# Front of the attention kernel: deferring the last projection block's stores to later blocks, and adding filler matmuls on TensorE around the bound check

A Trainium2 kernel in raw Bass, reviewed for correctness before it was run.

## The reference

~~~python
import numpy as np
import jax
import jax.numpy as jnp
def _softmax(x, axis=-1):
    return jax.nn.softmax(x, axis=axis)
def _gelu(x):
    return jax.nn.gelu(x, approximate=True)
def _silu(x):
    return jax.nn.silu(x)
def _sigmoid(x):
    return jax.nn.sigmoid(x)
def _layernorm(x, axis=-1, eps=1e-05):
    m = jnp.mean(x, axis=axis, keepdims=True)
    v = jnp.var(x, axis=axis, keepdims=True)
    return (x - m) / jnp.sqrt(v + eps)
def _scatter_add(tgt, idx, src, axis=0):
    return tgt.at[idx].add(src)
def _segment_sum(src, seg, n):
    return jax.ops.segment_sum(src, seg, n)
kernel_name = 'mk_seq_postln_d1_jaxref_r4_0c6e3d'
def setup_inputs(seed: int=0):
    np.random.seed(seed)
    _w = jnp.asarray
    def _L0_attn_setup():
        import jax, jax.numpy as jnp
        import numpy as np
        import math
        DIM = 256
        HEADS = 16
        HEAD_DIM = DIM // HEADS
        B, N = (1, 1024)
        key = jax.random.key(seed)
        k1, k2, k3, k4 = jax.random.split(key, 4)
        content = jax.random.normal(k1, (B, N, DIM), dtype=jnp.float32)
        Wq = jnp.eye(DIM, dtype=jnp.float32) + 0.02 * jax.random.normal(k2, (DIM, DIM), dtype=jnp.float32)
        Wk = jnp.eye(DIM, dtype=jnp.float32) + 0.02 * jax.random.normal(k3, (DIM, DIM), dtype=jnp.float32)
        Wv = jnp.eye(DIM, dtype=jnp.float32) + 0.02 * jax.random.normal(k4, (DIM, DIM), dtype=jnp.float32)
        return {'content': content, 'Wq': Wq, 'Wk': Wk, 'Wv': Wv}
    _L0_attn_in = _L0_attn_setup()
    def _L0_ffn_setup():
        import jax, jax.numpy as jnp
        import numpy as np
        import math
        DMODEL = 256
        DFF = 1024
        NUM_EXPERTS = 8
        TOPK = 2
        CAP_FACTOR = 1.25
        EPS = 1.1920929e-07
        def _trunc_normal(key, shape, fan_in, scale=1.0):
            std = scale * (1.0 / fan_in) ** 0.5
            return jax.random.truncated_normal(key, -2.0, 2.0, shape, jnp.float32) * std
        key = jax.random.key(seed)
        ks = jax.random.split(key, 5)
        return {'x': jax.random.normal(ks[0], (2, 512, DMODEL), jnp.float32), 'router_weight': _trunc_normal(ks[1], (NUM_EXPERTS, DMODEL), DMODEL), 'ff_pre_act_weight': _trunc_normal(ks[2], (NUM_EXPERTS, DFF, DMODEL), DMODEL), 'gate_weight': _trunc_normal(ks[3], (NUM_EXPERTS, DFF, DMODEL), DMODEL), 'ff_post_act_weight': _trunc_normal(ks[4], (NUM_EXPERTS, DMODEL, DFF), DFF)}
    _L0_ffn_in = _L0_ffn_setup()
    _d = {'L0_attn_content': _L0_attn_in['content'], 'L0_attn_Wq': _L0_attn_in['Wq'], 'L0_attn_Wk': _L0_attn_in['Wk'], 'L0_attn_Wv': _L0_attn_in['Wv'], 'L0_ffn_router_weight': _L0_ffn_in['router_weight'], 'L0_ffn_ff_pre_act_weight': _L0_ffn_in['ff_pre_act_weight'], 'L0_ffn_gate_weight': _L0_ffn_in['gate_weight'], 'L0_ffn_ff_post_act_weight': _L0_ffn_in['ff_post_act_weight']}
    _x0 = _d['L0_attn_content']
    _d['L0_attn_content'] = jax.random.normal(jax.random.fold_in(jax.random.key(seed), 1), (2, 2048, 256), dtype=_x0.dtype)
    del _x0
    return _d
def reference(L0_attn_content, L0_attn_Wq, L0_attn_Wk, L0_attn_Wv, L0_ffn_router_weight, L0_ffn_ff_pre_act_weight, L0_ffn_gate_weight, L0_ffn_ff_post_act_weight):
    def _L0_attn_ref(content, Wq, Wk, Wv):
        import jax, jax.numpy as jnp
        import numpy as np
        import math
        DIM = 256
        HEADS = 16
        HEAD_DIM = DIM // HEADS
        B, N = (1, 1024)
        b, n, d = content.shape
        Q = (content @ Wq).reshape(b, n, HEADS, HEAD_DIM)
        K = (content @ Wk).reshape(b, n, HEADS, HEAD_DIM)
        V = (content @ Wv).reshape(b, n, HEADS, HEAD_DIM)
        scores = jnp.einsum('bqhd,bkhd->bhqk', Q, K) / math.sqrt(HEAD_DIM)
        alpha = jax.nn.softmax(scores, axis=-1)
        causal = jnp.tril(jnp.ones((n, n), dtype=bool))
        alpha = jnp.where(causal, alpha, jnp.zeros((), dtype=alpha.dtype))
        Y = jnp.einsum('bhqk,bkhd->bqhd', alpha, V).reshape(b, n, d)
        return Y
    def _L0_ffn_ref(x, router_weight, ff_pre_act_weight, gate_weight, ff_post_act_weight):
        import jax, jax.numpy as jnp
        import numpy as np
        import math
        DMODEL = 256
        DFF = 1024
        NUM_EXPERTS = 8
        TOPK = 2
        CAP_FACTOR = 1.25
        EPS = 1.1920929e-07
        def _trunc_normal(key, shape, fan_in, scale=1.0):
            std = scale * (1.0 / fan_in) ** 0.5
            return jax.random.truncated_normal(key, -2.0, 2.0, shape, jnp.float32) * std
        orig_shape = x.shape
        h = x.reshape(-1, DMODEL)
        T = h.shape[0]
        logits = jnp.einsum('th,eh->te', h, router_weight)
        probs = jax.nn.softmax(logits.astype(jnp.float32), axis=-1)
        topk_probs, selected = jax.lax.top_k(probs, TOPK)
        topk_probs = topk_probs / jnp.maximum(topk_probs.sum(-1, keepdims=True), EPS)
        flat_tokens = jnp.repeat(jnp.arange(T), TOPK)
        flat_experts = selected.reshape(-1)
        flat_weights = topk_probs.reshape(-1)
        A = T * TOPK
        capacity = max(1, math.ceil(CAP_FACTOR * A / NUM_EXPERTS))
        weight_order = jnp.argsort(-flat_weights, stable=True)
        grouped_order = jnp.argsort(flat_experts[weight_order], stable=True)
        sort_order = weight_order[grouped_order]
        se = flat_experts[sort_order]
        st = flat_tokens[sort_order]
        sw = flat_weights[sort_order]
        counts = jnp.bincount(se, length=NUM_EXPERTS)
        offsets = jnp.cumsum(counts) - counts
        slot = jnp.arange(A) - offsets[se]
        keep = slot < capacity
        sw = jnp.where(keep, sw, 0.0)
        token_wsum = jnp.zeros(T, jnp.float32).at[st].add(sw)
        kept_w = sw / jnp.maximum(token_wsum[st], EPS)
        FC = NUM_EXPERTS * capacity
        dispatch = jnp.where(keep, se * capacity + slot, FC)
        expert_inputs = jnp.zeros((FC + 1, DMODEL), x.dtype).at[dispatch].set(h[st])
        expert_inputs = expert_inputs[:FC].reshape(NUM_EXPERTS, capacity, DMODEL)
        pre = jnp.einsum('ech,edh->ecd', expert_inputs, ff_pre_act_weight)
        gate = jnp.einsum('ech,edh->ecd', expert_inputs, gate_weight)
        expert_out = jnp.einsum('ecd,ehd->ech', pre * jax.nn.silu(gate), ff_post_act_weight)
        eo_flat = jnp.concatenate([expert_out.reshape(FC, DMODEL), jnp.zeros((1, DMODEL), x.dtype)], axis=0)
        updates = eo_flat[dispatch] * kept_w.astype(x.dtype)[:, None]
        out = jnp.zeros((T, DMODEL), x.dtype).at[st].add(updates)
        return out.reshape(orig_shape)
    x = L0_attn_content
    x = _layernorm(x + _L0_attn_ref(x, L0_attn_Wq, L0_attn_Wk, L0_attn_Wv), axis=-1)
    x = _layernorm(x + _L0_ffn_ref(x, L0_ffn_router_weight, L0_ffn_ff_pre_act_weight, L0_ffn_gate_weight, L0_ffn_ff_post_act_weight), axis=-1)
    return x
_drawn_inputs = setup_inputs
def setup_inputs(seed=0):
    import zlib
    import numpy as np
    out = dict(_drawn_inputs(seed))
    spreads = {}
    factors = {}
    for name, (base, spread) in spreads.items():
        noise = np.random.default_rng([zlib.crc32(name.encode()), seed]).standard_normal(out[name].shape)
        drawn = base * np.exp(spread * noise) if base else spread * noise
        out[name] = jnp.asarray(drawn.astype(out[name].dtype))
    for name, factor in factors.items():
        out[name] = (out[name] * factor).astype(out[name].dtype)
    return out
~~~

## The kernel before

This version passed the check below.

Parts that the change does not touch are left out, as marked.

~~~python
import concourse.bass as bass
from concourse import mybir
from contextlib import ExitStack
FP32 = mybir.dt.float32
BF16 = mybir.dt.bfloat16
FP32R = mybir.dt.float32r
I32 = mybir.dt.int32
U32 = mybir.dt.uint32
ALU = mybir.AluOpType
ACT = mybir.ActivationFunctionType
AX = mybir.AxisListType
P = 128
B, N, D = 2, 2048, 256
H, HD = 16, 16
T = B * N
NH = B * H
DC = D // P
TT = T // P
NT = N // P
BLK = 512
E, TOPK, F = 8, 2, 1024
FC = F // P
CAP = 1280
CT = CAP // P
GA = 512
GC = CAP - 2 * GA
NA, NC = GA // P, GC // P
NSLOT = E * CT
OHP = 8
LN_EPS = 1e-5
MOE_EPS = 1.1920929e-07
TAU_BITS = 30
BOUND_MAX = 30.0
KSPAN = 3 * BLK
NG = N // BLK
D_AT = (0, 512, 1024, 896)
def key_tiles():
    diag = [[(g, 4 * g + r, D_AT[r], BLK - P * r) for r in range(4)] for g in range(NG)]
    full = [(g, j) for g in range(NG) for j in range(4 * g)]
    off = [[(g, j, BLK * n, BLK) for n, (g, j) in enumerate(full[3 * f:3 * f + 3])] for f in range(8)]
    return [diag[0], off[0], off[1], diag[1], off[2], off[3], diag[2], off[4], off[5], diag[3], off[6], off[7]]
def query_tiles():
    pieces = []
    for i in range(NT - 1):
        lo, left = P * (i + 1), N - P * (i + 1)
        if left > KSPAN:
            pieces.append((i, lo, KSPAN, i))
            pieces.append((i, lo + KSPAN, left - KSPAN, NT + i))
        else:
            pieces.append((i, lo, left, i))
    tiles = []
    for i, lo, w, col in sorted(pieces, key=lambda x: -x[2]):
        for t in tiles:
            if sum(x[3] for x in t) + w <= KSPAN:
                t.append((i, sum(x[3] for x in t), lo, w, col))
                break
        else:
            tiles.append([(i, 0, lo, w, col)])
    return tiles
KT = key_tiles()
QT = query_tiles()
NK, NQ = len(KT), len(QT)
GH = 4
NGP = NH // GH
GPB = H // GH
VW = GH * (HD + 1)
VCOLS = NT * VW + 16
PIECE = 256
KEYS_THEN_QUERIES = (3, 4, 3) * 4
def score_slots():
    keys = [("K", m, h) for m in range(NK) for h in range(GH)]
    queries = [("Q", m, h) for h in range(GH) for m in range(NQ)]
    slots = []
    for many in KEYS_THEN_QUERIES:
        slots += [keys.pop(0) for _ in range(GH)] + [queries.pop(0) for _ in range(many)]
    assert not keys and not queries
    return slots
SLOTS = score_slots()
NS = len(SLOTS)
AT = {slot: t for t, slot in enumerate(SLOTS)}
QUERIES = [(m, h) for kind, m, h in SLOTS if kind == "Q"]
NQS = len(QUERIES)
DIAG = [0, 3, 6, 9]
S_RING, P_RING, O_RING, X_RING = 2, 2 * GH, 2, 3
# ... lines 85 to 96 left out
PIECES_OF = [pv_pieces(m) for m in range(NK)]
PV_AT = ((6, 7, 8, 9, 10), (13, 15, 16, 17, 18, 19), (20, 21, 22, 23, 24, 25), (27, 28, 29, 30, 31), (34, 36, 37, 38, 39, 40),
         (42, 43, 44, 45, 46, 47), (49, 50, 51, 52, 53), (56, 58, 59, 60, 61, 62), (64, 65, 66, 67, 68, 69), (71, 72, 73, 74, 75),
         (78, 79, 80, 81, 82, 83), (86, 87, 88, 89, 90, 91))
HIDE_AT = ((11, 12), (32, 33), (54, 55), (76, 77))
TURN_AT = (14, 35, 57, 93)
# ... lines 103 to 126 left out
AFTER, OPENS = products_after()
DVE_ORDER = ((1, "sum", 38, 0), (1, "sum", 39, 0), (0, "mask", 0, 0), (0, "mask", 0, 1), (0, "mask", 0, 2), (1, "take", 3, 0), (0, "mask", 0, 3),
# ... lines 129 to 161 left out
def program(nc, x_tok, x_T, wq, wk, wv, wr_T, w1_T, wg_T, w2_T, out):
    ctx = ExitStack()
    with ctx:
        def sem(name):
            return ctx.enter_context(nc.semaphore(name))
        def sb(stack, name, shape, dt=FP32):
            return stack.enter_context(nc.sbuf_tensor(name, shape, dt))
        def ps(stack, name, shape, dt=FP32):
            return stack.enter_context(nc.psum_tensor(name, shape, dt))
        split_dram = nc.dram_tensor("split_dram", (2, 3, NH * HD, N), BF16).ap()
        shift_dram = nc.dram_tensor("shift_dram", (2, NH, N), BF16).ap()
        v_dram = nc.dram_tensor("v_dram", (NGP, P, NT * VW), FP32).ap()
        h_dram = nc.dram_tensor("h_dram", (T, D), FP32).ap()
        acc_dram = nc.dram_tensor("acc_dram", (T, D), FP32).ap()
# ... lines 176 to 198 left out
        KR = 6 * HD
        AQ = ((0, 3), (1, 2), (2, 1))
        AK = ((0, 3), (3, 2), (5, 1))
        KS = KR + 2
        Q_DMAS, K_DMAS = 6, 6
        A_DMAS = Q_DMAS + K_DMAS
# ... lines 205 to 209 left out
        def load_queries(sp, aq, gg, done):
            for s, (part, times) in enumerate(AQ):
                for r in range(times):
                    at = (0, 3, 5)[s] + r
                    sp.dma_start(aq[at * HD:(at + 1) * HD, :, :], heads_of(split_dram[0, part], gg)).then_inc(done, 16)
        def load_keys(sp, ak, gg, ats, done):
            for at, k in ats:
                for part in range(k):
                    sp.dma_start(ak[(at + part) * HD:(at + part + 1) * HD, :, :], heads_of(split_dram[1, part], gg)).then_inc(done, 16)
        def load_columns(sp, aq, ak, heads, cols, done):
            for s, (part, times) in enumerate(AQ):
                for r in range(times):
                    at = (0, 3, 5)[s] + r
                    sp.dma_start(aq[at * HD:(at + 1) * HD, heads, cols], heads_of(split_dram[0, part], 0)[:, heads, cols]).then_inc(done, 16)
            for at, k in AK:
                for part in range(k):
                    sp.dma_start(ak[(at + part) * HD:(at + part + 1) * HD, heads, cols], heads_of(split_dram[1, part], 0)[:, heads, cols]).then_inc(done, 16)
        def load_shifts(sp, aq, gg, done):
            sp.dma_start(aq[KR:KS, :, :], shift_dram[:, gg * GH:(gg + 1) * GH, :]).then_inc(done, 16)
        def load_values(sp, v4, gg, done):
            sp.dma_start(v4[:, 0:NT * VW], v_dram[gg]).then_inc(done, 16)
        def load_one_head(sp, n, done):
            for s, (part, times) in enumerate(AQ):
                for r in range(times):
                    at = (0, 3, 5)[s] + r
                    sp.dma_start(aq0[at * HD:(at + 1) * HD, 0, :], split_dram[0, part, bass.ds(n * HD, HD), :]).then_inc(done, 16)
            for at, k in AK:
                sp.dma_start(ak0[at * HD:(at + k) * HD, 0, :], split_dram[1, 0:k, bass.ds(n * HD, HD), :]).then_inc(done, 16)
        ONE_DMAS = 6 + 3
        NB = T // BLK
        U = 2 * DC
        XR = 4
# ... lines 242 to 252 left out
        with ExitStack() as st, nc.Block() as block:
            xT = sb(st, "xT", [P, XR, DC, BLK])
            w_in = sb(st, "w_in", [P, 3, DC, D])
            w = [sb(st, f"w_{s}", [P, 3, DC, D], FP32R) for s in ("hi", "lo")]
            x = [sb(st, f"x_{s}", [P, 2, DC, BLK], FP32R) for s in ("hi", "lo")]
            PAIRS = ((0, 0), (1, 0), (0, 1))
            parts = sb(st, "parts", [P, 3, U, N], BF16)
            rest = sb(st, "rest", [P, 2, BLK])
            sq = sb(st, "sq", [P, U, BLK], BF16)
            vst = sb(st, "vst", [P, NB // B, GPB, 4, VW])
            qn = sb(st, "qn", [H, N])
            k8 = sb(st, "k8", [H, 1])
            kn = sb(st, "kn", [H, NB // B])
            qm = sb(st, "qm", [H, NB // B])
            kmax = sb(st, "kmax", [H, 1])
            qmax = sb(st, "qmax", [H, 1])
            none = sb(st, "none", [H, N], BF16)
            topb = sb(st, "topb", [H, B])
            top = sb(st, "top", [H, 1])
            topr = sb(st, "topr", [1, 1])
            proj = ps(st, "proj", [P, U, BLK])
            norm = ps(st, "norm", [P, 2, BLK])
            vps = ps(st, "vps", [P, 2, 2, D])
            @block.gpsimd
            def _(pool):
                pool.memset(ident[:], 0.0).then_inc(consts_ready, 1)
                pool.memset(ones[:], 1.0).then_inc(consts_ready, 1)
                pool.memset(one_head[:], 1.0).then_inc(consts_ready, 1)
                pool.memset(after[:], -1.0).then_inc(consts_ready, 1)
                pool.wait_ge(consts_ready, 4)
                pool.affine_select(out=ident[:], in_=ident[:], compare_op=ALU.not_equal, fill=1.0, base=0,
                                   pattern=[[-1, P]], channel_multiplier=1).then_inc(consts_ready, 1)
                pool.affine_select(out=before[:], in_=ones[:], compare_op=ALU.is_gt, fill=0.0, base=0,
                                   pattern=[[1, P]], channel_multiplier=-1).then_inc(consts_ready, 1)
                pool.affine_select(out=after[:], in_=after[:], compare_op=ALU.is_gt, fill=0.0, base=0,
                                   pattern=[[0, 4], [-1, P]], channel_multiplier=1).then_inc(consts_ready, 1)
                pool.affine_select(out=one_head[:], in_=one_head[:], compare_op=ALU.is_ge, fill=0.0, base=0,
                                   pattern=[[P, DC], [-HD, H]], channel_multiplier=1).then_inc(consts_ready, 1)
                pool.wait_ge(consts_ready, 8)
                pool.affine_select(out=one_head[:], in_=one_head[:], compare_op=ALU.is_ge, fill=0.0, base=HD - 1,
                                   pattern=[[-P, DC], [HD, H]], channel_multiplier=-1).then_inc(consts_ready, 1)
                pool.wait_ge(consts_ready, 9)
# ... lines 295 to 297 left out
                pool.wait_ge(none_ready, 2)
                pool.memset(vst[:].rearrange("p s g t (h c) -> p (s g t h) c", c=HD + 1)[:, :, HD:HD + 1], 1.0).then_inc(none_ready, 1)
                pool.memset(v4_0[:, NT * VW:VCOLS], 0.0).then_inc(none_ready, 1)
            @block.sync
            def _(sp):
                xT_view = x_T.rearrange("(c p) t -> p c t", p=P)
                def load_x(n):
                    sp.dma_start(xT[:, n % XR], xT_view[:, :, n * BLK:(n + 1) * BLK]).then_inc(xT_loaded[n % XR], 16)
                def load_w(m):
                    sp.dma_start(w_in[:, m], (wq, wk, wv)[m].rearrange("(c p) n -> p c n", p=P)).then_inc(w_loaded[m], 16)
# ... lines 308 to 318 left out
                for h in range(1, GH):
                    sp.dma_start(ak0[KR:KS, h, :], ak0[KR:KS, 0, :]).then_inc(minus_loaded, 16)
                for n in range(NB):
                    if n + XR < NB:
                        sp.wait_ge(x_split, DC * (n + 1))
                        load_x(n + XR)
                    if n == NG:
                        for k in range(NG):
                            sp.wait_ge(parts_stored[k], 16 * 7)
                        sp.wait_ge(none_stored, 16 * B)
                        sp.wait_ge(shift_stored[0], 16)
                    if n == NG:
                        load_columns(sp, aq0, ak0, slice(0, 1), slice(0, N), a_loaded[0])
                    if n == NG + 1:
                        load_shifts(sp, aq0, 0, a_loaded[0])
                        load_columns(sp, aq0, ak0, slice(1, GH), slice(0, BLK), a_loaded[0])
                    if n == NG + 2:
                        load_values(sp, v4_0, 0, v_loaded[0])
                    b, cols = n // NG, slice(n % NG * BLK, (n % NG + 1) * BLK)
                    for i in range(2):
                        sp.wait_ge(proj_split, U + U * n + DC * (i + 1))
                        for s in range(3):
                            sp.dma_start(split_dram[i, s, b * D:(b + 1) * D, cols].rearrange("(c p) t -> p c t", p=P),
                                         parts[:, s, DC * i:DC * (i + 1), cols]).then_inc(parts_stored[n % NG], 16)
                    sp.wait_ge(v_read, 4 + 4 * (n + 1))
                    at = n % NG * 4 * VW
                    sp.dma_start(v_dram[b * GPB:(b + 1) * GPB, :, at:at + 4 * VW].rearrange("g p c -> p g c"),
                                 vst[:, n % NG].rearrange("p g t c -> p g (t c)")).then_inc(parts_stored[n % NG], 16)
                    if n == NG - 1:
                        sp.wait_ge(shift_ready, 1)
                        sp.dma_start(shift_dram[0, 0:H, :], shift[:, 0, :]).then_inc(shift_stored[0], 16)
            @block.tensor
            def _(pe):
                pe.sem_inc(norm_ready, 1)
                pe.wait_ge(consts_ready, 9)
                def project(n):
                    pe.wait_ge(x_split, DC * (n + 1))
                    for u in range(U):
                        pe.wait_ge(w_split, u // DC + 1)
                        pe.wait_ge(proj_read, n * U + u + 1)
                        for c in range(DC):
                            for a, b in PAIRS:
                                last = nc.tensor.matmul(proj[:, u, :], w[a][:, u // DC, c, (u % DC) * P:(u % DC + 1) * P], x[b][:, n % 2, c, :],
                                                        start=(c == 0 and (a, b) == PAIRS[0]), stop=(c == DC - 1 and (a, b) == PAIRS[-1]))
                        last.then_inc(proj_ready, 1)
                def project_values(n, tiles):
                    pe.wait_ge(w_split, 3)
                    for t in tiles:
                        pe.wait_ge(v_read, 4 * n + 2 * (t // 2) + 2)
                        for c in range(DC):
                            for a, b in PAIRS:
                                last = nc.tensor.matmul(vps[:, t // 2, t % 2, :], x[a][:, n % 2, c, t * P:(t + 1) * P], w[b][:, 2, c, :],
                                                        start=(c == 0 and (a, b) == PAIRS[0]), stop=(c == DC - 1 and (a, b) == PAIRS[-1]))
                        last.then_inc(v_ready, 1)
                def norms(n):
                    pe.wait_ge(sq_ready, U * (n + 1))
                    pe.wait_ge(norm_read, 3 * n + 3)
                    for u in range(U):
                        last = nc.tensor.matmul(norm[0:H, u // DC, :], one_head[:, u % DC, :], sq[:, u, :],
                                                start=(u % DC == 0), stop=(u % DC == DC - 1))
                    last.then_inc(norm_ready, 1)
                for n in range(NB - 1):
                    project(n)
                    project_values(n, range(4))
                    norms(n)
                project(NB - 1)
                project_values(NB - 1, range(2))
                norms(NB - 1)
                project_values(NB - 1, range(2, 4))
                pe.wait_ge(top_ready, 1)
                nc.tensor.matmul(proj[0:1, 0, 0:H], top[:], ident[0:H, 0:H], start=True, stop=True).then_inc(top_row, 1)
            @block.scalar
            def _(act):
                act.sem_inc(v_read, 4)
                def split_w(m):
                    act.wait_ge(w_loaded[m], 16)
                    nc.scalar.activation(w[0][:, m], w_in[:, m], ACT.Copy).then_inc(w_hi, 1)
                def split_x(n):
                    act.wait_ge(xT_loaded[n % XR], n // XR * 16 + 16)
                    for c in range(DC):
                        nc.scalar.activation(x[0][:, n % 2, c, :], xT[:, n % XR, c, :], ACT.Copy).then_inc(x_hi, 1)
                def one_block(b, i, j):
                    if b * NB // B + 2 * i + j + 1 < NB:
                        split_x(b * NB // B + 2 * i + j + 1)
                    if b > 0:
                        act.wait_ge(parts_stored[2 * i + j], 16 * 7)
                    act.wait_ge(norm_ready, i * 2 + (b * (NB // B) + j + 1))
                    cols = bass.ds(i * (2 * BLK) + j * BLK, BLK)
                    for u in range(U + 1):
                        at = i * (2 * U) + (b * (U * NB // B) + j * U + u)
                        if u < U:
                            act.wait_ge(proj_ready, at + 1)
                            nc.scalar.activation(sq[:, u, :], proj[:, u, :], ACT.Square).then_inc(sq_ready, 1)
                            nc.scalar.activation(parts[:, 0, u, cols], proj[:, u, :], ACT.Copy).then_inc(hi_ready, 1)
                        if u >= 1:
                            act.wait_ge(proj_read, at + U)
                            nc.scalar.activation(parts[:, 1, u - 1, cols], rest[:, (u - 1) % 2, :], ACT.Copy).then_inc(mid_ready, 1)
                    if (b, i, j) == (0, 0, 0):
                        act.wait_ge(none_ready, 4)
                    for t in range(4):
                        act.wait_ge(v_ready, i * 8 + (b * (4 * NB // B) + 4 * j + 2 * (t // 2) + 2))
                        nc.scalar.activation(vst[:, bass.ds(i * 2 + j, 1), :, t, :].rearrange("p o g (h c) -> p (o g) h c", c=HD + 1)[:, :, :, 0:HD],
                                             vps[:, t // 2, t % 2, :].rearrange("p (g h d) -> p g h d", g=GPB, h=GH),
                                             ACT.Copy).then_inc(v_read, 1)
                split_w(0)
                split_x(0)
                split_w(1)
                split_w(2)
                for n in range(NB):
                    one_block(n // (NB // B), n % (NB // B) // 2, n % 2)
                act.wait_ge(norm_read, 3 * NB + 3 - 1)
                act.wait_ge(k8_ready, 1)
                nc.scalar.activation(shift[:, 1, 0:N - BLK], qn[:, 0:N - BLK], ACT.Identity, bias=k8[:], scale=0.125).then_inc(shift_ready, 1)
            @block.vector
            def _(dve):
# ... lines 434 to 443 left out
                def one_block(b, i, j):
# ... lines 445 to 447 left out
                    for u in range(U + 1):
                        at = i * (2 * U) + (b * (U * NB // B) + j * U + u)
                        if u < U:
                            dve.wait_ge(hi_ready, at + 1)
                            dve.wait_ge(proj_split, at + U - 1)
                            nc.vector.tensor_tensor(rest[:, u % 2, :], proj[:, u, :], hi[u], ALU.subtract).then_inc(proj_read, 1)
                        if u >= 1:
                            dve.wait_ge(mid_ready, at)
                            nc.vector.tensor_tensor(lo[u - 1], rest[:, (u - 1) % 2, :], mid[u - 1], ALU.subtract).then_inc(proj_split, 1)
                    dve.wait_ge(norm_ready, i * 2 + (b * (NB // B) + j + 2))
                    nc.vector.tensor_reduce(qm[:, bass.ds(i * 2 + j, 1)], norm[0:H, 0, :], AX.X, ALU.max).then_inc(norm_read, 1)
                    nc.vector.tensor_reduce(kn[:, bass.ds(i * 2 + j, 1)], norm[0:H, 1, :], AX.X, ALU.max).then_inc(norm_read, 1)
                    if not (b == B - 1 and i == (NB // B - 1) // 2 and j == 1):
                        copy_norms(bass.ds(i * (2 * BLK) + j * BLK, BLK))
                def copy_norms(cols):
                    nc.vector.tensor_copy(qn[:, cols], norm[0:H, 0, :]).then_inc(norm_read, 1)
                def bound_batch(b):
                    dve.wait_ge(norm_read, (b + 1) * (3 * NB // B) + 3 - b)
                    nc.vector.tensor_reduce(kmax[:], kn[:], AX.X, ALU.max).then_inc(dve1, 1)
                    nc.vector.tensor_reduce(qmax[:], qm[:], AX.X, ALU.max).then_inc(dve1, 1)
# ... lines 468 to 485 left out
                nc.vector.tensor_reduce(topr[:], proj[0:1, 0, 0:H], AX.X, ALU.max).then_inc(dve1, 1)
                dve.wait_ge(dve1, 3 * B + 1)
                nc.vector.tensor_scalar(flag[0:1, 0:1], topr[:], BOUND_MAX, None, ALU.is_gt).then_inc(flag_ready, 1)
                nc.vector.tensor_scalar(shift[:, 1, N - BLK:N], norm[0:H, 0, :], kmax[:], 0.125, ALU.add, ALU.mult).then_inc(shift_ready, 1)
        g_loaded, g_link, g_scores, g_read = sem("g_loaded"), sem("g_link"), sem("g_scores"), sem("g_read")
        g_max, g_row, g_row_sb, g_stored, g_over = sem("g_max"), sem("g_row"), sem("g_row_sb"), sem("g_stored"), sem("g_over")
        g_again = sem("g_again")
        with ExitStack() as st, nc.Block() as block:
            s_all = ps(st, "s_all", [P, N])
            m_ps = ps(st, "m_ps", [P, BLK])
            m_sb = sb(st, "m_sb", [P, NT])
            m_32 = sb(st, "m_32", [NT, P])
            m_row = sb(st, "m_row", [NT, 2, P], BF16)
            @block.sync
            def _(sp):
                sp.wait_ge(flag_ready, 1)
                loose = sp.value_load(flag[0:1, 0:1], min_val=0, max_val=1)
                with sp.If(loose > 0):
                    for n in range(NG):
                        sp.wait_ge(parts_stored[n], 16 * 7 * B)
                    sp.wait_ge(none_stored, 16 * B)
                    for b in range(B):
                        sp.wait_ge(shift_stored[b], 16)
                    sp.wait_ge(a_loaded[0], 16 * (2 * A_DMAS + 1))
                    with sp.Fori(0, NH) as n:
                        load_one_head(sp, n, g_loaded)
                        sp.wait_ge(g_row_sb, n * 1 + 1)
                        for s in range(2):
                            sp.dma_start(shift_dram[s, bass.ds(n, 1), :].rearrange("o (t q) -> (o t) q", q=P),
                                         m_row[:, s, :]).then_inc(g_stored, 16)
                        sp.wait_ge(g_stored, n * 32 + 32)
                        sp.sem_inc(g_over, 1)
                    load_queries(sp, aq0, 0, g_again)
                    load_keys(sp, ak0, 0, AK, g_again)
                    load_shifts(sp, aq0, 0, g_again)
                    sp.wait_ge(g_again, 16 * (A_DMAS + 1))
            @block.scalar
            def _(act):
                act.wait_ge(shift_ready, 1 + 2)
                act.dma_start(shift_dram[0, H:NH, :], shift[:, 1, :]).then_inc(shift_stored[1], 16)
            @block.tensor
            def _(pe):
                pe.wait_ge(flag_ready, 1)
                loose = pe.value_load(flag[0:1, 0:1], min_val=0, max_val=1)
                with pe.If(loose > 0):
                    with pe.Fori(0, NH) as n:
                        pe.wait_ge(g_loaded, n * (16 * ONE_DMAS) + 16 * ONE_DMAS)
                        for i in range(NT):
                            pe.wait_ge(g_read, n * NT + i + 1)
                            for k in range(NG):
                                last = nc.tensor.matmul(s_all[:, k * BLK:(k + 1) * BLK], aq0[0:KR, 0, i * P:(i + 1) * P],
                                                        ak0[0:KR, 0, k * BLK:(k + 1) * BLK], start=True, stop=True)
                            last.then_inc(g_scores, 1)
                        pe.wait_ge(g_read, n * NT + NT + 1)
                        nc.tensor.matmul(m_ps[0:NT, 0:P], m_sb[:], ident[:], start=True, stop=True).then_inc(g_row, 1)
            @block.vector
            def _(dve):
                dve.wait_ge(flag_ready, 1)
                loose = dve.value_load(flag[0:1, 0:1], min_val=0, max_val=1)
                with dve.If(loose > 0):
                    dve.sem_inc(g_read, 1)
                    with dve.Fori(0, NH) as n:
                        for i in range(NT):
                            dve.wait_ge(g_scores, n * NT + i + 1)
                            nc.vector.tensor_reduce(m_sb[:, i:i + 1], s_all[:], AX.X, ALU.max).then_inc(g_read, 1)
                        dve.wait_ge(g_row, n * 1 + 1)
                        nc.vector.tensor_scalar(m_32[:], m_ps[0:NT, 0:P], 0.25, None, ALU.mult).then_inc(g_link, 1)
                        dve.wait_ge(g_link, n * 2 + 1)
                        nc.vector.tensor_copy(m_row[:, 0, :], m_32[:]).then_inc(g_link, 1)
# ... lines 555 to 562 left out
        stats = ctx.enter_context(nc.sbuf_tensor("stats", [P, TT, 6], FP32, side="right"))
        x_sb = ctx.enter_context(nc.sbuf_tensor("x_sb", [P, TT, D], FP32, side="right"))
        x_at = nc.sbuf_top
        with ExitStack() as st, nc.Block() as block:
            probs = sb(st, "probs", [P, P_RING, KSPAN])
            probs_at = nc.sbuf_base - 4 * P_RING * KSPAN
            expq = sb(st, "expq", [P, X_RING, KSPAN])
            aq = [aq0, sb(st, "aq1", [P, GH, N], BF16)]
            ak = [ak0, sb(st, "ak1", [P, GH, N], BF16)]
            v4 = [v4_0, sb(st, "v4_1", [P, VCOLS])]
            hidden = sb(st, "hidden", [P, GH, 4, P])
            o_sb = sb(st, "o_sb", [P, O_RING, BLK])
            num = sb(st, "num", [P, NT, GH, HD + 1])
            attn = sb(st, "attn", [P, NT, GH * HD])
            sums = sb(st, "sums", [P, 2, NT + 3, GH])
            den = sb(st, "den", [P, NT, GH])
            inv = sb(st, "inv", [P, NT, GH])
            scores = [ps(st, f"scores{j}", [P, KSPAN]) for j in range(S_RING)]
            o_ps = [ps(st, f"o_ps{j}", [P, BLK]) for j in range(O_RING)]
            @block.sync
            def _(sp):
                load_columns(sp, aq[0], ak[0], slice(1, GH), slice(BLK, N), a_loaded[1])
                for n in range(NG):
                    sp.wait_ge(parts_stored[n], 16 * 7 * B)
                sp.wait_ge(minus_loaded, 16 * (GH - 1))
                sp.dma_start(ak[1][KR:KS, :, :], ak[0][KR:KS, :, :]).then_inc(minus_loaded, 16)
                sp.wait_ge(a_loaded[1], 16 * A_DMAS)
                load_queries(sp, aq[1], 1, a_loaded[1])
                load_keys(sp, ak[1], 1, AK, a_loaded[1])
                load_shifts(sp, aq[1], 1, a_loaded[1])
                load_values(sp, v4[1], 1, v_loaded[1])
                sp.dma_start(x_sb[:], x_tok.rearrange("(t p) d -> p t d", p=P)).then_inc(x_loaded, 16)
                sp.wait_ge(shift_stored[1], 16)
                for gg in range(2, NGP):
                    sp.wait_ge(scores_ready, (gg - 1) * NS)
                    load_queries(sp, aq[gg % 2], gg, a_loaded[gg % 2])
                    load_keys(sp, ak[gg % 2], gg, AK, a_loaded[gg % 2])
                    load_shifts(sp, aq[gg % 2], gg, a_loaded[gg % 2])
                    sp.wait_ge(pv_done, (gg - 1) * NK)
                    load_values(sp, v4[gg % 2], gg, v_loaded[gg % 2])
# ... lines 603 to 605 left out
            def _(pool):
                pool.wait_ge(parts_stored[NG - 1], 16 * 7 * B)
                pool.memset(sums[:], 0.0).then_inc(fills_ready, 1)
                pool.memset(v4[1][:, NT * VW:VCOLS], 0.0).then_inc(fills_ready, 1)
                pool.wait_ge(x_loaded, 16)
                for gg in range(NGP - 1):
                    pool.wait_ge(group_done, gg + 1)
                    b, at = gg // GPB, gg % GPB * GH * HD
                    cols = x_sb[:, b * NT:(b + 1) * NT, at:at + GH * HD]
                    nc.gpsimd.tensor_tensor(cols, cols, attn[:], ALU.add).then_inc(attn_added, 1)
            @block.tensor
            def _(pe):
# ... lines 618 to 667 left out
                WORK = {"pv": products, "hide": hide, "turn": turn}
# ... lines 669 to 684 left out
            def _(act):
                for gg in range(NGP):
                    for t, (kind, m, h) in enumerate(SLOTS):
# ... lines 688 to 696 left out
                        else:
# ... lines 698 to 700 left out
                            if n == 0:
                                for k in range(NG):
                                    act.wait_ge(parts_stored[k], 16 * 7 * B)
                            w = sum(u[3] for u in QT[m])
                            dst = expq[:, n % X_RING, 0:w]
                        nc.scalar.activation(dst, src[:, 0:w], ACT.Exp, scale=HD ** -0.5).then_inc(exp_done, 1)
            @block.vector
            def _(dve):
                LINKS = 3
                def mask(gg, g, h):
# ... lines 711 to 716 left out
                    fourth = tile[:, D_AT[3]:D_AT[3] + P]
                    nc.vector.tensor_tensor(hidden[:, h, 0:3, :], three, after[:, 0:3, :], ALU.mult).then_inc(hidden_ready, 1)
                    nc.vector.tensor_tensor(hidden[:, h, 3, :], fourth, after[:, 3, :], ALU.mult).then_inc(hidden_ready, 1)
                def sum_up(gg, n, _):
                    m, h = QUERIES[n]
                    at = gg * NQS + n
                    if at == 0:
                        dve.wait_ge(fills_ready, 2)
                        dve.wait_ge(parts_stored[NG - 1], 16 * 7 * B)
                    dve.wait_ge(exp_done, gg * NS + AT["Q", m, h] + 1)
                    for q, lo, _, w, col in QT[m]:
# ... lines 728 to 754 left out
                WORK = {"mask": mask, "sum": sum_up, "take": take, "gather": gather, "final": finish}
                for n in range(NG - 1):
                    dve.wait_ge(parts_stored[n], 16 * 7 * B)
                measured = 0
                for gg in range(NGP):
                    for back, work, x, i in DVE_ORDER:
                        if 0 <= gg - back < NGP:
                            WORK[work](gg - back, x, i)
                        if gg > GPB and work == "sum" and x % 5 == 4 and measured < NT:
                            if measured == 0:
                                dve.wait_ge(attn_added, GPB)
                            nc.vector.bn_stats(stats[:, measured, :], x_sb[:, measured, :]).then_inc(st_ready, 1)
                            measured += 1
# ... lines 768 to 775 left out
                cols = x_sb[:, NT:TT, (GPB - 1) * GH * HD:GPB * GH * HD]
                nc.vector.tensor_tensor(cols, cols, attn[:], ALU.add).then_inc(attn_added, 1)
        att.close()
        dve4, dve5 = sem("dve4"), sem("dve5")
# ... lines 780 to 788 left out
        GT = 4
        GB = NT // GT
        NGR = B * GB
        PIECES = [(k, part) for part in range(TT // OHP) for k in range(TOPK)]
        NP = len(PIECES)
# ... lines 794 to 806 left out
        LD = 8
        BY_ACT, BY_DVE, BY_POOL = 2, 4, 2
        LAST_TILES = ((0, 1), (2, 3))
        Y_AT = list(range(TT, TT + NA)) + list(range(TT + NA + NC, TT + 2 * NA + NC)) + list(range(TT + NA, TT + NA + NC))
        LASTJ = 1
        TURN_AT_F = 4
        BEFORE = slice(0, TT + NA + NC)
# ... lines 814 to 818 left out
        with ExitStack() as st, nc.Block() as block:
# ... lines 820 to 901 left out
            PAIRS = ((0, 0), (1, 0), (0, 1))
            ALL = slice(0, TT)
# ... lines 904 to 1053 left out
            def _(pe):
# ... lines 1055 to 1101 left out
                with pe.If(too_many > 0):
                    with pe.Fori(0, TAU_BITS) as i:
                        pe.wait_ge(cand_ready, i * 1 + 1)
                        nc.tensor.matmul(cand_ps, ones[:], cnt[:], start=True, stop=True).then_inc(cand_count, 1)
                    pe.wait_ge(cand_ready, TAU_BITS + 1)
                    nc.tensor.matmul(cand_ps, ones[:], cnt[:], start=True, stop=True).then_inc(cand_count, 1)
                    for n in range(2):
                        pe.wait_ge(keep_ready, n + 2)
# ... lines 1110 to 1112 left out
                def turn(j, g):
                    for c in range(DC):
                        for t in range(NA):
                            last = nc.tensor.transpose(xt_ps[c][:, t * P:(t + 1) * P], xin[j][:, g * NA + t, c * P:(c + 1) * P], ident[:])
                        last.then_inc(xt_ready, 1)
                def up(n, f, x, cols):
                    for k in range(2):
                        for c in range(DC):
# ... lines 1121 to 1138 left out
                def body(i, j, prep):
# ... lines 1140 to 1142 left out
                    for g in range(2):
                        if g == 1:
                            with pe.If(has > 0):
                                pe.wait_ge(mul_done, count(2 * FC, i, j, FC + 2))
                                pe.wait_ge(c_xt_split, before_it * DC + DC)
                                for f in range(FC):
                                    if f >= 2:
                                        pe.wait_ge(c_mul_done, before_it * FC + (f - 1))
                                    up(f, f, xTC, slice(0, GC)).then_inc(c_up_ready, 1)
                                pe.wait_ge(y_done, count(2 * NA, i, j, 2 * NA))
                                for f in range(FC):
# ... lines 1154 to 1156 left out
                        for f in range(FC):
# ... lines 1158 to 1160 left out
                            pe.wait_ge(mul_done, count(2 * FC, i, j, g * FC + f + 1))
                            up(f, f, xT, slice(g * GA, (g + 1) * GA)).then_inc(up_ready, 1)
                        if g == 0:
                            pe.wait_ge(xt_split, count(4, i, j, 4))
# ... lines 1165 to 1300 left out
            def _(dve):
# ... lines 1302 to 1481 left out
                def turn_lo(i, j, g):
                    for c in range(DC):
                        dve.wait_ge(xt_hi, count(4, i, j, g * DC + c + 1))
                        cols = slice(g * GA, (g + 1) * GA)
                        nc.vector.tensor_tensor(xT[1][:, c, cols], xt_ps[c][:], xT[0][:, c, cols].bitcast(FP32), ALU.subtract).then_inc(xt_split, 1)
                def lo_of_mid(f, n):
                    return nc.vector.tensor_tensor(mid2[1][:, f, 0:n], mid[f % 2][:, 0:n], mid2[0][:, f, 0:n].bitcast(FP32), ALU.subtract)
# ... lines 1489 to 1605 left out
def kernel(L0_attn_content, L0_attn_Wq, L0_attn_Wk, L0_attn_Wv, L0_ffn_router_weight, L0_ffn_ff_pre_act_weight,
# ... lines 1607 to 1624 left out
    args = [nc.dram_tensor(name, a.shape, mybir.dt.from_np(a.dtype), kind="ExternalInput").ap() for name, a in arrays.items()]
    out = nc.dram_tensor("out", (T, D), FP32, kind="ExternalOutput").ap()
# ... lines 1627 to 1630 left out
~~~

## The change

The change shortens the stretch between the projection phase and the attention phase. The key-part and value stores of the last token block are factored into `store_parts` and `store_values` and issued at the head of the attention block, or inside the rare rescaling branch, so that the sync engine does not hold up the end of the projection block. A few dependency-free matmuls of `ident` against `after` (`WARM = (3, 3)`) keep TensorE busy while the score bound is evaluated, so that its clock stays up when the first scores begin.

~~~diff
--- before.py
+++ after.py
@@ -59,8 +59,9 @@
     return tiles
 KT = key_tiles()
 QT = query_tiles()
 NK, NQ = len(KT), len(QT)
+WARM = (3, 3)
 GH = 4
 NGP = NH // GH
 GPB = H // GH
 VW = GH * (HD + 1)
@@ -272,8 +273,19 @@
             topr = sb(st, "topr", [1, 1])
             proj = ps(st, "proj", [P, U, BLK])
             norm = ps(st, "norm", [P, 2, BLK])
             vps = ps(st, "vps", [P, 2, 2, D])
+            def store_parts(sp, n, i):
+                b, cols = n // NG, slice(n % NG * BLK, (n % NG + 1) * BLK)
+                sp.wait_ge(proj_split, U + U * n + DC * (i + 1))
+                for s in range(3):
+                    sp.dma_start(split_dram[i, s, b * D:(b + 1) * D, cols].rearrange("(c p) t -> p c t", p=P),
+                                 parts[:, s, DC * i:DC * (i + 1), cols]).then_inc(parts_stored[n % NG], 16)
+            def store_values(sp, n):
+                b, at = n // NG, n % NG * 4 * VW
+                sp.wait_ge(v_read, 4 + 4 * (n + 1))
+                sp.dma_start(v_dram[b * GPB:(b + 1) * GPB, :, at:at + 4 * VW].rearrange("g p c -> p g c"),
+                             vst[:, n % NG].rearrange("p g t c -> p g (t c)")).then_inc(parts_stored[n % NG], 16)
             @block.gpsimd
             def _(pool):
                 pool.memset(ident[:], 0.0).then_inc(consts_ready, 1)
                 pool.memset(ones[:], 1.0).then_inc(consts_ready, 1)
@@ -333,18 +345,12 @@
                         load_shifts(sp, aq0, 0, a_loaded[0])
                         load_columns(sp, aq0, ak0, slice(1, GH), slice(0, BLK), a_loaded[0])
                     if n == NG + 2:
                         load_values(sp, v4_0, 0, v_loaded[0])
-                    b, cols = n // NG, slice(n % NG * BLK, (n % NG + 1) * BLK)
-                    for i in range(2):
-                        sp.wait_ge(proj_split, U + U * n + DC * (i + 1))
-                        for s in range(3):
-                            sp.dma_start(split_dram[i, s, b * D:(b + 1) * D, cols].rearrange("(c p) t -> p c t", p=P),
-                                         parts[:, s, DC * i:DC * (i + 1), cols]).then_inc(parts_stored[n % NG], 16)
-                    sp.wait_ge(v_read, 4 + 4 * (n + 1))
-                    at = n % NG * 4 * VW
-                    sp.dma_start(v_dram[b * GPB:(b + 1) * GPB, :, at:at + 4 * VW].rearrange("g p c -> p g c"),
-                                 vst[:, n % NG].rearrange("p g t c -> p g (t c)")).then_inc(parts_stored[n % NG], 16)
+                    store_parts(sp, n, 0)
+                    if n + 1 < NB:
+                        store_parts(sp, n, 1)
+                        store_values(sp, n)
                     if n == NG - 1:
                         sp.wait_ge(shift_ready, 1)
                         sp.dma_start(shift_dram[0, 0:H, :], shift[:, 0, :]).then_inc(shift_stored[0], 16)
             @block.tensor
@@ -386,8 +392,10 @@
                 norms(NB - 1)
                 project_values(NB - 1, range(2, 4))
                 pe.wait_ge(top_ready, 1)
                 nc.tensor.matmul(proj[0:1, 0, 0:H], top[:], ident[0:H, 0:H], start=True, stop=True).then_inc(top_row, 1)
+                for n in range(WARM[0]):
+                    nc.tensor.matmul(vps[:, 0, :, :].rearrange("p a d -> p (a d)"), ident[:], after[:].rearrange("p r k -> p (r k)"), start=True, stop=True)
             @block.scalar
             def _(act):
                 act.sem_inc(v_read, 4)
                 def split_w(m):
@@ -500,10 +508,13 @@
             def _(sp):
                 sp.wait_ge(flag_ready, 1)
                 loose = sp.value_load(flag[0:1, 0:1], min_val=0, max_val=1)
                 with sp.If(loose > 0):
-                    for n in range(NG):
+                    store_parts(sp, NB - 1, 1)
+                    store_values(sp, NB - 1)
+                    for n in range(NG - 1):
                         sp.wait_ge(parts_stored[n], 16 * 7 * B)
+                    sp.wait_ge(parts_stored[NG - 1], 16 * 7 * B)
                     sp.wait_ge(none_stored, 16 * B)
                     for b in range(B):
                         sp.wait_ge(shift_stored[b], 16)
                     sp.wait_ge(a_loaded[0], 16 * (2 * A_DMAS + 1))
@@ -526,8 +537,10 @@
             @block.tensor
             def _(pe):
                 pe.wait_ge(flag_ready, 1)
                 loose = pe.value_load(flag[0:1, 0:1], min_val=0, max_val=1)
+                for n in range(WARM[1]):
+                    nc.tensor.matmul(m_ps[:], ident[:], after[:].rearrange("p r k -> p (r k)"), start=True, stop=True)
                 with pe.If(loose > 0):
                     with pe.Fori(0, NH) as n:
                         pe.wait_ge(g_loaded, n * (16 * ONE_DMAS) + 16 * ONE_DMAS)
                         for i in range(NT):
@@ -580,8 +593,10 @@
             scores = [ps(st, f"scores{j}", [P, KSPAN]) for j in range(S_RING)]
             o_ps = [ps(st, f"o_ps{j}", [P, BLK]) for j in range(O_RING)]
             @block.sync
             def _(sp):
+                store_parts(sp, NB - 1, 1)
+                store_values(sp, NB - 1)
                 load_columns(sp, aq[0], ak[0], slice(1, GH), slice(BLK, N), a_loaded[1])
                 for n in range(NG):
                     sp.wait_ge(parts_stored[n], 16 * 7 * B)
                 sp.wait_ge(minus_loaded, 16 * (GH - 1))
~~~

## The check

The check is the build for the chip, then a run in the instruction-level simulator with its race detector on. The run must end, and the outputs must be finite and agree with the reference within bounds. The ways it can end:

A. it passes
B. a data race: two accesses to the same memory (SBUF, PSUM or DRAM) that nothing orders, a PSUM bank conflict among them
C. a semaphore race: a wait that different increments can meet, or an increment or clear that is not ordered with a wait and can change what the wait sees
D. deadlock or hang: instructions wait on each other for ever, whether the build finds the cycle, the simulator stops, or the run times out
E. NaN or inf turns up in an output or on the way
F. wrong values: finite, but they differ from the reference by more than the check allows
G. a read of memory that was never written or still holds another tile's data, or an access out of bounds
H. the build refuses the kernel: no space, an operand or instruction that the hardware rules do not allow, or a check of the builder such as low-precision accumulation
I. the chip stops the program with an error

## The review, before the run

**Deferred stores, counts.** `parts_stored[3]` gets 7 increments from n = 3 and 3 from `store_parts(sp, 7, 0)`. The attention block adds 3 + 1, giving 14 × 16 = 16·7·B, the value awaited. Nothing before that point waits for the full value on the tight path. ACT's `16 * 7` wait for block 7 is met by n = 3 alone. The moved waits need `proj_split` ≥ 36 and `v_read` ≥ 36, and both semaphores end at 36. No deadlock appears.

**Deferred stores, memory.** `parts` and `vst` are now read after their stack closed. Relative to the block base, by declared sizes, `parts` is 51200..100352 and `vst` slot 3 is 121600..125952.
- `probs` ends at 49152, so the first key exponentials are clear.
- `expq` (49152..67584) covers part 0. ACT first does `act.wait_ge(parts_stored[k], 16 * 7 * B)` for every k.
- `aq1` and `ak1` cover parts 1 and 2. The sync engine fills them after its loop over all `parts_stored`.
- `hidden` (104768..112960) touches only slots 0 and 1 of `vst`, which DVE's `range(NG - 1)` waits cover.
- `num` ends at 121408, just below slot 3.
- `sums` and `attn` reach slot 3. Pool waits for `parts_stored[NG - 1]` before clearing `sums`, and `sum_up` waits for it before DVE goes on.

**DRAM.** The deferred stores write batch 1. The `load_columns` issued beside them reads group 0 of batch 0, so they are disjoint. Batch 1 groups load after the full waits.

**Rescaling branch.** If `loose` were 1, the four stores would run twice, and the second set would pass waits already met. For these normal inputs the bound (largest |q|² + |k|²)/8 is roughly 14 against 30, assuming the hidden lines scale it like `shift`. The branch should not run.

**Filler matmuls, second set.** `m_ps` should land in bank 4, which held `norm[:, 0]`. DVE's last `shift` operation reads that bank after raising `flag_ready`, so `flag_ready` alone does not order them. Safety rests on the barrier at the end of the block. Moving stores out of that block makes sense only if such a barrier exists.

**Filler matmuls, first set.** This place deserves the least trust. The three matmuls write `vps[:, 0, :, :]`, a whole bank, inside the projection block and so before its barrier. That bank holds value tiles 0 and 1 of block 7, which ACT copies into `vst` with `.then_inc(v_read, 1)`.

TensorE's last `v_read` wait is in `project_values(7, range(2, 4))`: 4·7 + 2 + 2 = 32. With the initial 4, 32 means that all tiles of blocks 0 to 6 were read. Block 7's tiles 0 and 1 are read only at 34.

The only later wait is `pe.wait_ge(top_ready, 1)`, which the visible code places on DVE. DVE's latest dependence on ACT there is `mid_ready` for u = 3. In ACT's program that copy precedes the four `vst` copies. The norm reductions, `kmax`, `qmax` and `top` depend on TensorE's norms and on DVE itself, not on those copies. DVE's path is probably slower than ACT's copies, so the timing may come out right, but no semaphore orders the read before the overwrite.

The Trainium skill's PSUM page says a TensorE write against a ScalarE read in the same bank and quadrant is a collision. A wait on `v_read` ≥ 34 would close this, as would a bank such as `proj[:, 1]`, whose readers precede `top_ready`. The hidden DVE lines could hold such a wait, but nothing DVE does there needs one.

**Shapes and numerics.** `after` flattens to 512 columns, `ident` is 128 × 128, and each output fills one fp32 bank. Both operands are initialised before `consts_ready` reaches 9. No filler result is read.

Chances: A 0.18, B 0.72, C 0.02, D 0.02, E 0.01, F 0.01, G 0.02, H 0.02, I 0.00.

Forecast: B

## The result

The version failed with a data race.

~~~text
PsumBankConflict: PSUM bank conflict (core 0): PE WRITE(vps) and the earlier Activation READ(vps) both use PSUM bank 6, partitions 0-31, and nothing orders them: the earlier instruction is Activation instruction #145 and engine PE is only synchronized with Activation instructions through #143. Two engines may not access one 2048-byte PSUM bank within the same 32-partition quadrant at the same time, reads included and whether or not their bytes overlap (here partitions 0-127 on Activation and 0-127 on PE): the bank is one single-ported RAM per partition and the hardware does not arbitrate. On trn2 the NEFF runs to completion and NRT reports TRAINIUM_NC_ERROR_TYPE_PSUM_COLLISION (NRT_EXEC_COMPLETED_WITH_ERR, code 1004), a colliding read can return corrupted data and a colliding Activation or DVE write is mostly dropped; measured for every pairing of a PE write, an Activation read or write and a DVE read or write in one block, clean across quadrants and across banks. Order the two with a semaphore wait, or put them on different banks. (neuron-cc's scheduler fences such pairs, in a pass concourse does not run; Tile serializes the accesses to each PSUM bank.)
Prior Instruction I-1024 : ACT Activation wait:S[v_ready]>=30 out=[dt.float32@vst_set+3332:[[4352, 128], [272, 4], [17, 4], [1, 16]]] in=[dt.float32@vps_set+256:[[1024, 128], [1, 256]], 0, 1, 0] func=ActivationFunctionType.Copy  update:S[v_read]++1
Current Instruction I-756 :  PE Matmult out=[dt.float32@vps_set:[[1024, 128], [1, 512]]] in=[dt.float32@after_set:[[512, 128], [1, 512]], dt.float32@ident_set:[[128, 128], [1, 128]]] start_tensor_calc=True stop_tensor_calc=True tile_size=(128, 128) tile_position=(0, 0) 
~~~

## The repair

A later version passed the same check. Against the failing version:

~~~diff
--- before.py
+++ after.py
@@ -268,29 +268,29 @@
             kmax = sb(st, "kmax", [H, 1])
             qmax = sb(st, "qmax", [H, 1])
             none = sb(st, "none", [H, N], BF16)
             topb = sb(st, "topb", [H, B])
             top = sb(st, "top", [H, 1])
             topr = sb(st, "topr", [1, 1])
             proj = ps(st, "proj", [P, U, BLK])
             norm = ps(st, "norm", [P, 2, BLK])
             vps = ps(st, "vps", [P, 2, 2, D])
-            def store_parts(sp, n, i):
+            def store_parts(sp, n, i, done):
                 b, cols = n // NG, slice(n % NG * BLK, (n % NG + 1) * BLK)
                 sp.wait_ge(proj_split, U + U * n + DC * (i + 1))
                 for s in range(3):
                     sp.dma_start(split_dram[i, s, b * D:(b + 1) * D, cols].rearrange("(c p) t -> p c t", p=P),
-                                 parts[:, s, DC * i:DC * (i + 1), cols]).then_inc(parts_stored[n % NG], 16)
-            def store_values(sp, n):
+                                 parts[:, s, DC * i:DC * (i + 1), cols]).then_inc(done, 16)
+            def store_values(sp, n, done):
                 b, at = n // NG, n % NG * 4 * VW
                 sp.wait_ge(v_read, 4 + 4 * (n + 1))
                 sp.dma_start(v_dram[b * GPB:(b + 1) * GPB, :, at:at + 4 * VW].rearrange("g p c -> p g c"),
-                             vst[:, n % NG].rearrange("p g t c -> p g (t c)")).then_inc(parts_stored[n % NG], 16)
+                             vst[:, n % NG].rearrange("p g t c -> p g (t c)")).then_inc(done, 16)
             @block.gpsimd
             def _(pool):
                 pool.memset(ident[:], 0.0).then_inc(consts_ready, 1)
                 pool.memset(ones[:], 1.0).then_inc(consts_ready, 1)
                 pool.memset(one_head[:], 1.0).then_inc(consts_ready, 1)
                 pool.memset(after[:], -1.0).then_inc(consts_ready, 1)
                 pool.wait_ge(consts_ready, 4)
                 pool.affine_select(out=ident[:], in_=ident[:], compare_op=ALU.not_equal, fill=1.0, base=0,
                                    pattern=[[-1, P]], channel_multiplier=1).then_inc(consts_ready, 1)
@@ -340,22 +340,22 @@
                         sp.wait_ge(none_stored, 16 * B)
                         sp.wait_ge(shift_stored[0], 16)
                     if n == NG:
                         load_columns(sp, aq0, ak0, slice(0, 1), slice(0, N), a_loaded[0])
                     if n == NG + 1:
                         load_shifts(sp, aq0, 0, a_loaded[0])
                         load_columns(sp, aq0, ak0, slice(1, GH), slice(0, BLK), a_loaded[0])
                     if n == NG + 2:
                         load_values(sp, v4_0, 0, v_loaded[0])
-                    store_parts(sp, n, 0)
+                    store_parts(sp, n, 0, parts_stored[n % NG])
                     if n + 1 < NB:
-                        store_parts(sp, n, 1)
-                        store_values(sp, n)
+                        store_parts(sp, n, 1, parts_stored[n % NG])
+                        store_values(sp, n, parts_stored[n % NG])
                     if n == NG - 1:
                         sp.wait_ge(shift_ready, 1)
                         sp.dma_start(shift_dram[0, 0:H, :], shift[:, 0, :]).then_inc(shift_stored[0], 16)
             @block.tensor
             def _(pe):
                 pe.sem_inc(norm_ready, 1)
                 pe.wait_ge(consts_ready, 9)
                 def project(n):
                     pe.wait_ge(x_split, DC * (n + 1))
@@ -388,19 +388,19 @@
                     project_values(n, range(4))
                     norms(n)
                 project(NB - 1)
                 project_values(NB - 1, range(2))
                 norms(NB - 1)
                 project_values(NB - 1, range(2, 4))
                 pe.wait_ge(top_ready, 1)
                 nc.tensor.matmul(proj[0:1, 0, 0:H], top[:], ident[0:H, 0:H], start=True, stop=True).then_inc(top_row, 1)
                 for n in range(WARM[0]):
-                    nc.tensor.matmul(vps[:, 0, :, :].rearrange("p a d -> p (a d)"), ident[:], after[:].rearrange("p r k -> p (r k)"), start=True, stop=True)
+                    nc.tensor.matmul(proj[:, 1, :], ident[:], after[:].rearrange("p r k -> p (r k)"), start=True, stop=True)
             @block.scalar
             def _(act):
                 act.sem_inc(v_read, 4)
                 def split_w(m):
                     act.wait_ge(w_loaded[m], 16)
                     nc.scalar.activation(w[0][:, m], w_in[:, m], ACT.Copy).then_inc(w_hi, 1)
                 def split_x(n):
                     act.wait_ge(xT_loaded[n % XR], n // XR * 16 + 16)
                     for c in range(DC):
@@ -490,36 +490,37 @@
                 nc.vector.tensor_scalar(k8[:], kmax[:], 0.125, None, ALU.mult).then_inc(k8_ready, 1)
                 dve.wait_ge(dve1, 3 * B)
                 nc.vector.tensor_reduce(top[:], topb[:], AX.X, ALU.max).then_inc(top_ready, 1)
                 dve.wait_ge(top_row, 1)
                 nc.vector.tensor_reduce(topr[:], proj[0:1, 0, 0:H], AX.X, ALU.max).then_inc(dve1, 1)
                 dve.wait_ge(dve1, 3 * B + 1)
                 nc.vector.tensor_scalar(flag[0:1, 0:1], topr[:], BOUND_MAX, None, ALU.is_gt).then_inc(flag_ready, 1)
                 nc.vector.tensor_scalar(shift[:, 1, N - BLK:N], norm[0:H, 0, :], kmax[:], 0.125, ALU.add, ALU.mult).then_inc(shift_ready, 1)
         g_loaded, g_link, g_scores, g_read = sem("g_loaded"), sem("g_link"), sem("g_scores"), sem("g_read")
-        g_max, g_row, g_row_sb, g_stored, g_over = sem("g_max"), sem("g_row"), sem("g_row_sb"), sem("g_stored"), sem("g_over")
+        g_parts, g_row, g_row_sb, g_stored, g_over = sem("g_parts"), sem("g_row"), sem("g_row_sb"), sem("g_stored"), sem("g_over")
         g_again = sem("g_again")
         with ExitStack() as st, nc.Block() as block:
             s_all = ps(st, "s_all", [P, N])
             m_ps = ps(st, "m_ps", [P, BLK])
             m_sb = sb(st, "m_sb", [P, NT])
             m_32 = sb(st, "m_32", [NT, P])
             m_row = sb(st, "m_row", [NT, 2, P], BF16)
             @block.sync
             def _(sp):
                 sp.wait_ge(flag_ready, 1)
                 loose = sp.value_load(flag[0:1, 0:1], min_val=0, max_val=1)
                 with sp.If(loose > 0):
-                    store_parts(sp, NB - 1, 1)
-                    store_values(sp, NB - 1)
+                    store_parts(sp, NB - 1, 1, g_parts)
+                    store_values(sp, NB - 1, g_parts)
                     for n in range(NG - 1):
                         sp.wait_ge(parts_stored[n], 16 * 7 * B)
-                    sp.wait_ge(parts_stored[NG - 1], 16 * 7 * B)
+                    sp.wait_ge(parts_stored[NG - 1], 16 * (7 * (B - 1) + 3))
+                    sp.wait_ge(g_parts, 16 * 4)
                     sp.wait_ge(none_stored, 16 * B)
                     for b in range(B):
                         sp.wait_ge(shift_stored[b], 16)
                     sp.wait_ge(a_loaded[0], 16 * (2 * A_DMAS + 1))
                     with sp.Fori(0, NH) as n:
                         load_one_head(sp, n, g_loaded)
                         sp.wait_ge(g_row_sb, n * 1 + 1)
                         for s in range(2):
                             sp.dma_start(shift_dram[s, bass.ds(n, 1), :].rearrange("o (t q) -> (o t) q", q=P),
@@ -588,20 +589,20 @@
             num = sb(st, "num", [P, NT, GH, HD + 1])
             attn = sb(st, "attn", [P, NT, GH * HD])
             sums = sb(st, "sums", [P, 2, NT + 3, GH])
             den = sb(st, "den", [P, NT, GH])
             inv = sb(st, "inv", [P, NT, GH])
             scores = [ps(st, f"scores{j}", [P, KSPAN]) for j in range(S_RING)]
             o_ps = [ps(st, f"o_ps{j}", [P, BLK]) for j in range(O_RING)]
             @block.sync
             def _(sp):
-                store_parts(sp, NB - 1, 1)
-                store_values(sp, NB - 1)
+                store_parts(sp, NB - 1, 1, parts_stored[NG - 1])
+                store_values(sp, NB - 1, parts_stored[NG - 1])
                 load_columns(sp, aq[0], ak[0], slice(1, GH), slice(BLK, N), a_loaded[1])
                 for n in range(NG):
                     sp.wait_ge(parts_stored[n], 16 * 7 * B)
                 sp.wait_ge(minus_loaded, 16 * (GH - 1))
                 sp.dma_start(ak[1][KR:KS, :, :], ak[0][KR:KS, :, :]).then_inc(minus_loaded, 16)
                 sp.wait_ge(a_loaded[1], 16 * A_DMAS)
                 load_queries(sp, aq[1], 1, a_loaded[1])
                 load_keys(sp, ak[1], 1, AK, a_loaded[1])
                 load_shifts(sp, aq[1], 1, a_loaded[1])
~~~

## Which parts matter

Each of these was run through the same check:

- only the part of the repair at lines 397 to 397 (from `nc.tensor.matmul(vps[:, 0, :, :].rearrange("p a d -> p (a d)"), ident[`) of the failing version: passed the check
- only the part of the repair at lines 499 to 499 (from `g_max, g_row, g_row_sb, g_stored, g_over = sem("g_max"), sem("g_row"),`) of the failing version: failed with a data race, as before

## Why

**The fault.** The first set of filler matmuls writes a PSUM bank that ScalarE may still be reading:

`nc.tensor.matmul(vps[:, 0, :, :].rearrange("p a d -> p (a d)"), ident[:], ...)`

`proj` takes four banks (0 to 3), `norm` two (4 and 5) and `vps` two (6 and 7). So `vps[:, 0, :, :]` is the whole of bank 6, the bank in the message. For the last token block, n = 7, that bank holds value tiles 0 and 1, which ScalarE copies into `vst`.

**Which read.** The message's earlier instruction waits for `v_ready` ≥ 30. In ScalarE's `one_block` with b = i = j = 1, `i * 8 + (b * (4 * NB // B) + 4 * j + 2 * (t // 2) + 2)` is 8 + 16 + 4 + 0 + 2 = 30 for t = 0 and t = 1. The input offset of 256 selects t = 1. The output offset agrees: slot 3 starts at 3·4·4·68 = 3264, and one tile more is 3332.

**What TensorE had waited for.** Its last wait on `v_read` is in `project_values(NB - 1, range(2, 4))`: 4·7 + 2 + 2 = 32. The count starts at 4 and blocks 0 to 6 add 28, so 32 covers no tile of block 7. Tiles 0 and 1 of block 7 raise it to 33 and 34.

After that TensorE waits only for `top_ready`, which VectorE raises. For token block 7, VectorE's visible direct waits on ScalarE are on `hi_ready` and `mid_ready`. The last `mid_ready` copy stands before the four `vst` copies in ScalarE's program.

The message's numbers fit this. Before its closing `shift` activation, ScalarE issues 3 activations for the weights, 16 for `x` and 16 per block, which is 147. The last four of these are the `vst` copies of block 7, #144 to #147. So #143 is the last `mid` copy, and #145 is tile 1. TensorE is "only synchronized with Activation instructions through #143". The copy of tile 0 (#144) is equally unordered.

The old kernel had no such pair. Its last TensorE write in this block goes to `proj[0:1, 0, 0:H]`, in bank 0.

**The repair.** Line 397 now writes `proj[:, 1, :]`, bank 1. ScalarE's reads of that bank come before VectorE's wait on `hi_ready`. VectorE's own read precedes its `top_ready` increment. TensorE has waited for that increment before the fillers. VectorE's later `topr` reduction reads bank 0, so it does not meet them either.

This removes the conflicting access and does not merely hide it. The run with only this line changed passed, so the line is sufficient. The change at line 499 alone failed as before; it only renames `g_max` to `g_parts`.

**Unrelated lines.** The `done` argument, `g_parts` and the split waits in the `loose` branch are not needed for this check. They repair something else. In the failing version the four deferred stores run twice when `loose` is 1, both times on `parts_stored[NG - 1]`. That takes it past 16·7·B, and later waits on that value no longer cover the second set.

**Not settled.** The message does not say which of the three fillers it caught. No run shows the `loose` branch being taken. An alternative repair, `pe.wait_ge(v_read, 34)` before the fillers, would also order the pair, at the cost of holding TensorE for ScalarE (not run).

## On a chip

Yes, if the two overlap in time: the Trainium skill's page "PSUM — Partial Sum Buffer" says a TensorE write and a ScalarE read in one bank and quadrant raise `PSUM_COLLISION` (status 1004) and that the read mostly returns wrong data. By the code, a filler that lands before ScalarE's copy would also replace the value tile with filler output. Whether the timing on a chip brings them together is not shown.

## The review in hindsight

The review chose B and named the lines, the bank and the pair that the tool reported. The deciding step was to set TensorE's last wait against the counter: "32 means that all tiles of blocks 0 to 6 were read. Block 7's tiles 0 and 1 are read only at 34." It then followed `top_ready` back to `mid_ready` for u = 3, and saw that ScalarE issues that copy before the four `vst` copies. The message's #143 against #145 is the same gap.

It also refused to accept likely timing as order: "no semaphore orders the read before the overwrite". Its suggestion of `proj[:, 1]` is what the repair does, and it noticed the doubled stores in the rescaling branch, which the repair also changes.

One small flaw: it said that `top_ready` is raised on a line "which the visible code places on DVE". That line was among those left out. The repair's context shows it, and confirms the guess.

## What to carry to other kernels

A filler or warm-up matmul is a PSUM write like any other, even when nobody reads its result. For the bank it targets, list every read and write by the other engines, before and after it, and find the wait that orders each one against it, in semaphore values. A wait on a third engine's signal covers ScalarE no further than the last ScalarE instruction which that engine had waited for, directly or through another engine, before it signalled. If an access remains unordered, add a wait or look for a bank whose accesses are all ordered against the filler; here moving the filler to another bank passed the check.
